# A change to a kernel

A Trainium2 kernel in raw Bass. Each change is traced through the code before it is run; then its result is given, and at the end why.

## The inputs

From the reference program:

~~~python
kernel_name = 'mk_early_fusion_d1_tok_img1024_r4_a58a12'
~~~

The reference program's inputs, by name, type and shape:

~~~text
x: float32 [8, 3, 96, 96]
txt: float32 [8, 128, 256]
L0_tok_W: float32 [256, 768]
L0_tok_b: float32 [256]
L0_attn_w_q: float32 [16, 64, 256]
L0_attn_w_k: float32 [16, 64, 256]
L0_attn_w_v: float32 [16, 64, 256]
L0_attn_w_o: float32 [1024, 256]
L0_ffn_w_gate: float32 [1024, 256]
L0_ffn_w_up: float32 [1024, 256]
L0_ffn_w_down: float32 [256, 1024]
~~~

## The kernel

This version passes the check below. Parts that the changes do not touch are left out, as marked.

~~~python
from contextlib import ExitStack
import numpy as np
import concourse.bass as bass
from concourse import mybir
ALU = mybir.AluOpType
ACT = mybir.ActivationFunctionType
AX = mybir.AxisListType
F32 = mybir.dt.float32
F32R = mybir.dt.float32r
BF16 = mybir.dt.bfloat16
BATCH, CH, IMG = 8, 3, 96
PATCH = 16
GRID = IMG // PATCH
N_IMG = GRID * GRID
N_TXT = 128
T = N_IMG + N_TXT
DIM = 256
HEADS, DH = 16, 64
INNER = 1024
P = 128
UNIT = 2
UNITS = BATCH // UNIT
TILES = 3
UT = UNIT * T
IMG_ROWS = UNIT * N_IMG
ROWS = [IMG_ROWS, P, P]
PAIRS = HEADS // 2
STEPS = UNIT * PAIRS
C2 = DIM // P
EPS = 1e-5
MAGIC = 12582912.0
MASKED = -3.0e38
SCALE = DH ** -0.5
# ... lines 34 to 56 stand in the diff
    def __init__(self):
        self.n = 0
    def next(self):
        self.n += 1
        return self.n
# ... lines 62 to 67 left out
class Kept:
    def __init__(self, nc, ctx):
# ... lines 70 to 72 left out
        self.ident_b = sb("ident_b", [P, P], BF16)
        self.causal_b = sb("causal_b", [P, P], BF16)
        self.causal_img = sb("causal_img", [N_IMG, N_IMG], F32)
# ... lines 76 to 80 left out
        self.wqk_hi = sb("wqk_hi", [P, C2, 2 * HEADS * DH], F32R)
        self.wqk_lo = sb("wqk_lo", [P, C2, 2 * HEADS * DH], F32R)
        self.wv_hi = sb("wv_hi", [P, C2, HEADS * DH], F32R)
        self.wv_lo = sb("wv_lo", [P, C2, HEADS * DH], F32R)
        self.wo_hi = sb("wo_hi", [P, PAIRS, DIM], F32R)
        self.wo_lo = sb("wo_lo", [P, PAIRS, DIM], F32R)
        self.wgu_t = sb("wgu_t", [P, C2, 2 * INNER], BF16)
        self.wd_t = sb("wd_t", [P, INNER // P, DIM], BF16)
        self.w_mean = sb("w_mean", [P, 3], F32)
        self.late = sb("late", [P, 3 * 2048 + 1024], F32)
# ... lines 91 to 98 left out
def prepare(nc, data, kept):
    ctx = ExitStack()
    with ctx:
# ... lines 102 to 105 left out
        ident, ident_b, causal_b, causal_img = kept.ident, kept.ident_b, kept.causal_b, kept.causal_img
        h_all, half_power = kept.h_all, kept.half_power
        ln_stats, ln_mv, ln_rstd = kept.ln_stats, kept.ln_mv, kept.ln_rstd
        GROUPS = 2
        XROWS = BATCH * CH * GRID // GROUPS
# ... lines 111 to 113 left out
        x_t = sb("x_t", [P, 2, CH, BATCH, GRID, GRID], F32)
# ... lines 115 to 148 left out
        with nc.Block() as block:
# ... lines 150 to 164 left out
            def _(act):
# ... lines 166 to 172 left out
                nc.scalar.activation(x_perm[:, 0, :, :].rearrange("r w (a b) -> r a w b", b=PATCH), x_rows[:, 0, :].rearrange(
                    "r (a w b) -> r a w b", a=PATCH, b=PATCH), ACT.Copy).then_inc(x_ordered, 1)
                for n in range(3):
                    act.wait_ge(bank_full, number["tok", n] + 1)
                    nc.scalar.activation(v_tok(tok_t, n), bank_of("tok", n), ACT.Copy).then_inc(act_freed, 1)
                for w in range(1, GRID, 2):
                    act.wait_ge(bank_full, number["x", w] + 1)
                    nc.scalar.activation(x_t[:, 0, :, :, :, w], x_bank(w)[:, 0, :, :, :], ACT.Copy)
                    nc.scalar.activation(x_t[:, 1, :, :, :, w], x_bank(w)[:, 1, :, :, :], ACT.Copy).then_inc(act_freed, 1)
                for n in range(12):
                    act.wait_ge(bank_full, number["qkv", n] + 1)
                    hi, _ = qkv_parts(kept, n)
                    nc.scalar.activation(hi, bank_of("qkv", n), ACT.Copy).then_inc(hi_ready, 1)
# ... lines 186 to 200 left out
            def _(pe):
# ... lines 202 to 209 left out
                for n in range(3):
                    bank = claim("tok", n).rearrange("p (k e r) -> p k e r", k=2, e=2)
                    for k in range(2):
                        half, c = divmod(2 * n + k, CH)
# ... lines 214 to 219 left out
                for w in range(GRID):
                    bank = claim("x", w)[:, 0:2 * GROUPS * XROWS].rearrange("p (k g r) -> p k g r", k=2, g=GROUPS)
# ... lines 222 to 228 left out
                for kind, n, _ in jobs[number["embed", 0]:]:
                    if kind == "embed":
                        bank = claim(kind, n)
                        for k in range(CHUNKS):
                            half, c = divmod(k, CH)
# ... lines 234 to 237 left out
                    else:
                        m, rest = divmod(n, 4)
                        c, g = divmod(rest, 2)
                        bank = claim(kind, n).rearrange("p (r q) -> p r q", q=P)
# ... lines 242 to 246 left out
            def _(dve):
# ... lines 248 to 253 left out
                for w in range(0, GRID, 2):
                    dve.wait_ge(bank_full, number["x", w] + 1)
                    nc.vector.tensor_copy(x_t[:, 0, :, :, :, w], x_bank(w)[:, 0, :, :, :])
                    nc.vector.tensor_copy(x_t[:, 1, :, :, :, w], x_bank(w)[:, 1, :, :, :]).then_inc(dve_freed, 1)
                dve.wait_ge(bias_in, 32)
                nc.vector.tensor_tensor(bias[:, :], bias[:, :], pos_sb[:, :], ALU.add).then_inc(bias_ready, 1)
                def low_part(n):
                    dve.wait_ge(hi_ready, n + 1)
                    hi, lo = qkv_parts(kept, n)
                    nc.vector.tensor_tensor(lo, bank_of("qkv", n), hi.bitcast(F32), ALU.subtract).then_inc(dve_freed, 1)
# ... lines 264 to 294 left out
    def after(self, per_unit, k):
        value = START + self.offset * per_unit + k
        return value if self.register is None else value + self.register * per_unit
# ... lines 298 to 305 left out
def layers(nc, data, kept):
    ctx = ExitStack()
    with ctx:
# ... lines 309 to 314 left out
        ident, ident_b, causal_b, causal_img = kept.ident, kept.ident_b, kept.causal_b, kept.causal_img
# ... lines 316 to 325 left out
        NP, NQ, NT = 3, 3, 3
# ... lines 327 to 334 left out
        y_hi = sb("y_hi", [P, PAIRS, UT], F32R)
        y_lo = sb("y_lo", [P, PAIRS, UT], F32R)
# ... lines 337 to 346 left out
        taken = Count()
# ... lines 348 to 355 left out
        xq_b = late(TILES * DIM // 2).bitcast(BF16).rearrange("p (t k) -> p t k", t=TILES)
        xq_t = late(TILES * DIM // 2).bitcast(BF16).rearrange("p (t c r) -> p t c r", t=TILES, c=C2)
        hid_b = late(INNER // 2).bitcast(BF16)
        hid_t = late(INNER // 2).bitcast(BF16).rearrange("p (j r) -> p j r", r=P)
        N_PROBS, N_PT, N_PTN = NP * 2 * T, NT * 2 * P, NQ * 2 * N_TXT
        probs = kept.late[:, 0:N_PROBS].rearrange("p (b h k) -> p b h k", b=NP, h=2)
        pt_txt = kept.late[:, N_PROBS:N_PROBS + N_PT].rearrange("p (b k) -> p b k", b=NT)
        p_txt_n = kept.late[:, 2 * INNER:2 * INNER + N_PTN].rearrange("p (b h k) -> p b h k", b=NQ, h=2)
        pt_img = late(NT * T)[0:2 * N_IMG, :].rearrange("p (b k) -> p b k", b=NT)
        bank_a = psum("bank_a", [P, BANK])
        bank_d = psum("bank_d", [P, BANK])
        s_ps = psum("s_ps", [P, 2, BANK])
        pt_ps = psum("pt_ps", [P, 2, BANK])
        y_ps = psum("y_ps", [P, 2, BANK])
# ... lines 370 to 372 left out
        turn_ps = y_ps[:, 0, :].bitcast(BF16).rearrange("p (j r) -> p j r", r=P)
# ... lines 374 to 378 left out
        a_full, a_free, d_full, d_free = names("a_full a_free d_full d_free")
        s_full, max_ready, exp_done, inv_ready, p_ready = names("s_full max_ready exp_done inv_ready p_ready")
        pt_full, pt_copied, y_full, y_hi_ready, y_lo_ready = names("pt_full pt_copied y_full y_hi_ready y_lo_ready")
        img_max, img_shifted, img_exp, img_sum, img_inv, img_ready = names(
            "img_max img_shifted img_exp img_sum img_inv img_ready")
        st2_ready, mean2_ready, var2_ready, rstd2_ready, norm_chain, xq_ready = names(
            "st2_ready mean2_ready var2_ready rstd2_ready norm_chain xq_ready")
        xt2_full, xt2_ready, gate_full, relu_done, gate_ready = names("xt2_full xt2_ready gate_full relu_done gate_ready")
        up_full, hid_ready, hid_chain, hid_q_ready, hid_b_ready = names(
            "up_full hid_ready hid_chain hid_q_ready hid_b_ready")
        turn_full, turn_done, down_full, down_done = names("turn_full turn_done down_full down_done")
# ... lines 390 to 394 left out
        TXT = [slice(0, N_TXT), slice(N_IMG, T)]
        IMG_AT = [slice(N_TXT, T), slice(0, N_IMG)]
        TILE_COLS = [slice(N_TXT, N_TXT + IMG_ROWS), slice(0, N_TXT), slice(UT - N_TXT, UT)]
        def of_sample(s, part):
            return slice(s * T + part[s].start, s * T + part[s].stop)
        LAG_T, LAG = 3, 4
        UPS = 2 * TILES
        PLACE = {t: n for n, t in enumerate(TILE_ORDER)}
        PREP_BANKS = [s_ps[:, 0, :], s_ps[:, 1, :], y_ps[:, 0, :], y_ps[:, 1, :], s_ps[:, 0, :], s_ps[:, 1, :]]
# ... lines 404 to 406 left out
        def prepared(n):
            if n < 4:
                m, c = divmod(n, 2)
                return kept.wgu_t[:, c, m * INNER:(m + 1) * INNER]
            return kept.wd_t[:, (n - 4) * 4:(n - 3) * 4, :].rearrange("p j e -> p (j e)")
        with nc.Block() as block:
            @block.sync
            def _(sp):
                def move_values(n):
                    sp.wait_ge(a_free, START + n * A_JOBS + A_AT["v", 0])
                    sp.wait_ge(d_free, START + n * D_JOBS + D_AT["v", 0])
                    sp.wait_ge(y_full, START + n * STEPS)
                    sp.wait_ge(zeroed, 3)
                    for s in range(UNIT):
                        for e in range(2):
                            src = v_img[s * N_IMG:(s + 1) * N_IMG, :].rearrange("p (n e d) -> p n e d", e=2, d=DH)
                            sp.dma_start(v_bd[e * N_IMG:(e + 1) * N_IMG, s, :, e, :], src[:, :, e, :]).then_inc(v_bd_ready, 16)
                def store(n, t):
                    sp.wait_ge(down_done, START + n * TILES + PLACE[t] + 1)
                    rows = h_all[:, n * TILES + t, :]
                    if t == 0:
                        for s in range(UNIT):
                            sp.dma_start(data.out[n * UNIT + s, 0:N_IMG, :], rows[s * N_IMG:(s + 1) * N_IMG, :]).then_inc(stored, 16)
                    else:
                        sp.dma_start(data.out[n * UNIT + t - 1, N_IMG:T, :], rows).then_inc(stored, 16)
                sp.dma_start(wo_nat, data.w_o.rearrange("(r p) c -> p r c", p=P)).then_inc(wo_in, 16)
                sp.sem_inc(v_bd_ready, START)
# ... lines 434 to 443 stand in the diff
            def _(pool):
                def one_pass(unit, last):
                    if last:
                        pool.wait_ge(var2_ready, last.after(1, 1))
# ... lines 448 to 450 left out
                    def image_rows(b):
                        pool.wait_ge(img_inv, unit.after(4, b + 1))
                        nc.gpsimd.tensor_tensor(
                            p_img[:, b, :, :], p_img[:, b, :, :],
                            inv_img[:, b, :].unsqueeze(2).to_broadcast([N_IMG, 8, N_IMG]), ALU.mult).then_inc(img_ready, 1)
                    if not last:
                        pool.wait_ge(wo_hi_ready, 1)
                        nc.gpsimd.tensor_tensor(kept.wo_lo[:, :, :], wo_nat, kept.wo_hi[:, :, :].bitcast(F32),
                                                ALU.subtract).then_inc(wo_parted, 1)
                    for b in range(3):
                        image_rows(b)
                    for j in range(STEPS):
                        pool.wait_ge(inv_ready, unit.after(STEPS, j + 1))
                        pool.wait_ge(pt_full, unit.after(STEPS, max(j + 1 - NQ, 0)))
                        for dst, part in ((p_txt_n, TXT), (p_img_n, IMG_AT)):
                            cols = part[j // PAIRS]
                            ins = nc.gpsimd.tensor_tensor(
                                dst[:, j % NQ, :, :], probs[:, j % NP, :, cols],
                                row_inv[:, j % NP, :].unsqueeze(2).to_broadcast([P, 2, cols.stop - cols.start]), ALU.mult)
                        ins.then_inc(p_ready, 1)
# ... lines 471 to 480 left out
            @block.scalar
            def _(act):
                def one_pass(unit, last):
                    def ffn(kind, t, half):
# ... lines 485 to 494 stand in the diff
                            nc.scalar.activation(gate2[0:n, half, :], s_ps[0:n, 0, :], ACT.Relu).then_inc(relu_done, 1)
                            act.wait_ge(relu_done, last.after(UPS, k + 1))
                            nc.scalar.activation(gate2[0:n, half, :], gate2[0:n, half, :], ACT.Square).then_inc(gate_ready, 1)
                        elif kind == "turn":
                            act.wait_ge(turn_full, last.after(TILES, place + 1))
                            if place > 0:
                                act.wait_ge(down_full, last.after(TILES, place))
                            nc.scalar.activation(hid_t[:, :, 0:n], turn_ps[:, :, 0:n], ACT.Copy).then_inc(turn_done, 1)
                        elif kind == "cast":
                            act.wait_ge(hid_q_ready, last.after(TILES, place + 1))
                            if place > 0:
                                act.wait_ge(turn_full, last.after(TILES, place))
                            nc.scalar.activation(hid_b[0:n, :], hid[0:n, place % 2, :], ACT.Identity,
                                                 bias=magic_neg[0:n, :]).then_inc(hid_b_ready, 1)
                    def between(n):
                        for step in (FFN_PLAN.get(n, []) if last else []):
                            ffn(*step)
                        for step in (PREP_PLAN.get(n, []) if not last else []):
                            prep(*step)
# ... lines 514 to 520 stand in the diff
                            nc.scalar.activation(kept.wo_hi[:, :, :], wo_nat, ACT.Copy).then_inc(wo_hi_ready, 1)
                        elif kind == "abs":
                            act.wait_ge(kept.ffn_in[k], 16)
                            nc.scalar.activation(scratch[k], ffn_nat[:, k, :], ACT.Abs,
                                                 accum_out=abs_sum[:, k:k + 1]).then_inc(abs_ready, 1)
                        elif kind == "quant":
# ... lines 527 to 531 left out
                            nc.scalar.activation(ternary[k], ffn_nat[:, k, :], ACT.Identity, bias=magic_neg[:, :]).then_inc(quant_ready, 1)
                        elif kind == "turn" and k % 2:
                            act.wait_ge(prep_full, k + 1)
                            nc.scalar.activation(prepared(k), PREP_BANKS[k].bitcast(BF16), ACT.Copy).then_inc(prep_act, 1)
                    def img_exps(b):
                        act.wait_ge(img_shifted, unit.after(4, b + 1))
                        nc.scalar.activation(p_img[:, b, :, :], p_img[:, b, :, :], ACT.Exp).then_inc(img_exp, 1)
                    def exps(j):
                        act.wait_ge(max_ready, unit.after(STEPS, j + 1))
                        act.wait_ge(p_ready, unit.after(STEPS, max(j + 1 - NP, 0)))
                        for h in range(2):
                            ins = nc.scalar.activation(
# ... lines 544 to 549 stand in the diff
                        return
                    for c in range(C2):
                        act.wait_ge(d_full, unit.after(D_JOBS, D_AT["x_t", c]))
                        nc.scalar.activation(xt_hi[:, c, :], pt_ps[:, c, 0:UT], ACT.Copy).then_inc(xt_hi_ready, 1)
                    for p in range(PAIRS):
                        act.wait_ge(a_full, unit.after(A_JOBS, A_AT["k", p]))
                        if p == 0:
                            act.wait_ge(s_full, unit.after(STEPS, 0))
                        bank = k_banks[p % 2]
# ... lines 559 to 565 stand in the diff
                            nc.scalar.activation(v_img[:, 0:BANK], bank_a[0:IMG_ROWS, :], ACT.Copy).then_inc(a_free, 1)
                        else:
                            act.wait_ge(y_full, unit.after(STEPS, 0))
                            if not last:
                                act.wait_ge(wo_parted, 1)
# ... lines 571 to 584 stand in the diff
            @block.tensor
            def _(pe):
                def products(out, left, right, first=0, stop=3 * C2):
                    terms = [(c, lh, rh) for c in range(stop // 3) for lh, rh in ((0, 0), (1, 0), (0, 1))]
                    for n, (c, lh, rh) in list(enumerate(terms))[first:]:
                        ins = nc.tensor.matmul(out, left(lh, c), right(rh, c), start=(n == 0), stop=(n == len(terms) - 1))
                    return ins
                x_halves, qk_halves, v_halves = (xt_hi, xt_lo), (kept.wqk_hi, kept.wqk_lo), (kept.wv_hi, kept.wv_lo)
                y_halves, wo_halves = (y_hi, y_lo), (kept.wo_hi, kept.wo_lo)
                def project(of, t, chunks):
# ... lines 595 to 601 stand in the diff
                    for p in chunks:
                        for lh, rh in ((0, 0), (1, 0), (0, 1)):
                            ins = nc.tensor.matmul(bank[0:n, 0:DIM], y_halves[lh][:, p, TILE_COLS[t]], wo_halves[rh][:, p, :],
                                                   start=(p == 0 and lh == rh), stop=(p == PAIRS - 1 and rh == 1))
                    if chunks.stop == PAIRS:
                        ins.then_inc(proj_full, 1)
                def one_pass(unit, last):
# ... lines 609 to 624 stand in the diff
                                for c in range(C2):
                                    ins = nc.tensor.matmul(s_ps[0:n, m, :], xq_t[:, t, c, 0:n], kept.wgu_t[:, c, at:at + BANK],
                                                           start=(c == 0), stop=(c == C2 - 1))
# ... lines 628 to 633 stand in the diff
                            ins.then_inc(turn_full, 1)
                        elif kind == "down":
                            pe.wait_ge(turn_done, last.after(TILES, place + 1))
                            pe.wait_ge(down_done, last.after(TILES, place))
                            for j in range(INNER // P):
                                ins = nc.tensor.matmul(down_ps[0:n, :], hid_t[:, j, 0:n], kept.wd_t[:, j, :],
                                                       start=(j == 0), stop=(j == INNER // P - 1))
                            ins.then_inc(down_full, 1)
                    def prep(kind, k):
                        if kind == "mean":
                            pe.wait_ge(abs_ready, 3)
                            pe.wait_ge(ones_ready, 1)
                            nc.tensor.matmul(y_ps[:, 1, 0:3], ones[:, :], abs_sum[:, :], start=True, stop=True).then_inc(mean_full, 1)
                        elif kind == "turn":
# ... lines 648 to 652 left out
                            bank = PREP_BANKS[k].bitcast(BF16).rearrange("p (r q) -> p r q", q=P)
                            for r in range(8):
# ... lines 655 to 659 left out
                                ins = nc.tensor.transpose(bank[:, r, :], src, ident_b[:, :])
                            ins.then_inc(prep_full, 1)
                    def between(n):
                        if unit and IMG_GAP <= n < IMG_GAP + 4:
                            image_scores(n - IMG_GAP)
                        for step in (FFN_PLAN.get(n, []) if last else []):
                            ffn(*step)
# ... lines 667 to 673 stand in the diff
                        project(last, 0, range(PAIRS // 2))
                    if unit:
                        pe.wait_ge(xh_ready, unit.after(TILES, TILES))
                        pe.wait_ge(pt_copied, unit.after(STEPS, 0))
                        for c in range(C2):
                            for t in range(TILES):
                                ins = nc.tensor.transpose(pt_ps[:, c, TILE_COLS[t]], xh[0:ROWS[t], t, c * P:(c + 1) * P],
                                                          ident[0:ROWS[t], 0:ROWS[t]])
                            ins.then_inc(d_full, 1)
                    if last:
                        project(last, 0, range(PAIRS // 2, PAIRS))
                    if not unit:
                        for n in range(GAPS):
                            between(n)
                        return
                    def taken(kind, job):
                        if kind == "a":
                            pe.wait_ge(a_free, unit.after(A_JOBS, A_AT[job] if job else 0))
                        else:
                            pe.wait_ge(d_free, unit.after(D_JOBS, D_AT[job]))
                    taken("d", ("x_t", C2 - 1))
                    if last:
                        pe.wait_ge(sum2_ready, last.after(TILES, 1))
                    taken("a", None)
                    for p in range(PAIRS):
                        if p >= 2:
                            taken("d", ("q", p - 2))
                        products(q_banks[p % 2][:, 0:UT], lambda h, c: qk_halves[h][:, c, p * P:(p + 1) * P],
                                 lambda h, c: x_halves[h][:, c, :]).then_inc(d_full, 1)
                        if p >= 2:
                            taken("a", ("k", p - 2))
                        at = HEADS * DH + p * P
                        products(k_banks[p % 2][:, 0:UT], lambda h, c: qk_halves[h][:, c, at:at + P],
                                 lambda h, c: x_halves[h][:, c, :]).then_inc(a_full, 1)
                        between(p)
                    def image_scores(b):
                        first = (b % 2) * 4
                        taken("a", ("k", first + 3))
                        taken("d", ("q", PAIRS - 1) if b < 2 else ("img", b - 2))
                        if b == 0 and not last:
                            pe.wait_ge(zeroed, 3)
                        s, bank = b // 2, pt_ps[:, b % 2, :]
                        for n in range(4):
                            ins = nc.tensor.matmul(
                                bank[0:N_IMG, n * IMG_ROWS:(n + 1) * IMG_ROWS], q_t[:, first + n, of_sample(s, IMG_AT)],
                                k_bd[:, first + n, :, of_sample(s, IMG_AT)], start=(n == 0), stop=True, skip_group_check=True)
                        ins.then_inc(d_full, 1)
                    def scores(j):
                        s, p = divmod(j, PAIRS)
                        if j == 0 and last:
                            pe.wait_ge(hid_ready, last.after(UPS, UPS))
                        if j == 0 and not last:
                            pe.wait_ge(prep_dve, 4)
                            pe.wait_ge(prep_act, 3)
                        pe.wait_ge(exp_done, unit.after(STEPS, max(j - 1, 0)))
                        out = s_ps[:, j % 2, 0:2 * T].rearrange("q (h k) -> q h k", h=2)
                        nc.tensor.matmul(out, q_t[:, p, of_sample(s, TXT)], k_bd[:, p, :, s * T:(s + 1) * T],
                                         start=True, stop=False, skip_group_check=True)
                        for h in range(2):
# ... lines 733 to 745 stand in the diff
                            taken("d", ("img", 2 + j))
                        pe.wait_ge(p_ready, unit.after(STEPS, j + 1))
                        pe.wait_ge(pt_copied, unit.after(STEPS, max(j - 1, 0)))
                        pe.wait_ge(img_ready, unit.after(4, j // 4 + 1))
                        bank = pt_ps[:, j % 2, :]
                        for h in range(2):
                            nc.tensor.transpose(bank[:, h * P:(h + 1) * P], p_txt_n[:, j % NQ, h, :], ident[:, :])
                        of_img = bank[0:2 * N_IMG, 2 * P:2 * P + T]
                        nc.tensor.transpose(of_img[:, IMG_AT[s]], p_img[:, j // 4, 2 * (j % 4):2 * (j % 4) + 2, :].rearrange(
                            "q h k -> q (h k)"), ident[0:N_IMG, 0:N_IMG])
                        nc.tensor.transpose(of_img[:, TXT[s]], p_img_n[:, j % NQ, :, :].rearrange(
                            "q h k -> q (h k)"), ident[:, :]).then_inc(pt_full, 1)
                    def values(j):
# ... lines 759 to 766 stand in the diff
                        pe.wait_ge(pt_copied, unit.after(STEPS, j + 1))
                        pe.wait_ge(y_lo_ready, unit.after(STEPS, max(j - 1, 0)))
                        out = y_ps[:, j % 2, :]
                        nc.tensor.matmul(out[:, 0:T], v_bd[:, s, p, :, :].rearrange("k e d -> k (e d)"), pt_img[:, j % NT, :],
                                         start=True, stop=False, skip_group_check=True)
                        for h in range(2):
                            ins = nc.tensor.matmul(out[h * DH:(h + 1) * DH, TXT[s]],
                                                   v_txt[:, s, (2 * p + h) * DH:(2 * p + h + 1) * DH],
# ... lines 775 to 789 stand in the diff
                for_passes(pe, one_pass)
            @block.vector
            def _(dve):
                def one_pass(unit, last):
                    chain = {norm_chain: Count(), hid_chain: Count()}
                    def link(ins, count, per_unit):
                        ins.then_inc(count, 1)
                        dve.wait_ge(count, last.after(per_unit, chain[count].next()))
                    def residual(of, t):
                        n = ROWS[t]
                        dve.wait_ge(proj_full, of.after(TILES, PLACE[t] + 1))
                        nc.vector.tensor_tensor(sum2[0:n, t, :], proj_banks[t][0:n, 0:DIM], h_all[0:n, of.tile(t), :],
                                                ALU.add).then_inc(sum2_ready, 1)
                        dve.wait_ge(sum2_ready, of.after(TILES, PLACE[t] + 1))
                        nc.vector.bn_stats(st2[0:n, t, :], sum2[0:n, t, :]).then_inc(st2_ready, 1)
                    def statistics():
# ... lines 806 to 808 left out
                        nc.vector.tensor_tensor(mv2[:, :, 1], mean_e, mean_o, ALU.subtract)
# ... lines 810 to 815 left out
                    def norm(t):
                        n = ROWS[t]
                        dve.wait_ge(rstd2_ready, last.after(1, 1))
                        am = amax[0:n, t, :]
                        link(nc.vector.tensor_scalar(x2[0:n, t, :], sum2[0:n, t, :], mv2[0:n, t, 0:1], rstd2[0:n, t:t + 1],
                                                     ALU.subtract, ALU.mult), norm_chain, NORM_LINKS)
# ... lines 822 to 828 left out
                        nc.vector.tensor_scalar(xq_b[0:n, t, :], x2[0:n, t, :], -MAGIC, 127.0, ALU.add, ALU.min).then_inc(xq_ready, 1)
# ... lines 830 to 832 left out
                    def ffn(kind, t, half):
                        n, place = ROWS[t], PLACE[t]
                        am, h = amax[0:n, t, :], hid[0:n, place % 2, :]
                        if kind == "up":
# ... lines 837 to 839 left out
                            dve.wait_ge(hid_b_ready, last.after(TILES, max(place - 1, 0)))
                            nc.vector.tensor_tensor(h[:, half * BANK:(half + 1) * BANK], s_ps[0:n, 1, :], gate2[0:n, half, :],
                                                    ALU.mult).then_inc(hid_ready, 1)
                        elif kind == "scale":
                            dve.wait_ge(hid_ready, last.after(UPS, 2 * place + 2))
# ... lines 845 to 850 left out
                        elif kind == "down":
                            dve.wait_ge(down_full, last.after(TILES, place + 1))
                            nc.vector.scalar_tensor_tensor(h_all[0:n, last.tile(t), :], down_ps[0:n, :], am[:, 6:7], sum2[0:n, t, :],
                                                           ALU.mult, ALU.add).then_inc(down_done, 1)
                    def prep(kind, k):
                        if kind == "turn":
# ... lines 857 to 860 left out
                        if kind == "quant":
# ... lines 862 to 869 left out
                        nc.vector.tensor_scalar(w_mean[:, :], y_ps[:, 1, 0:3], 1.0 / (INNER * DIM), EPS,
# ... lines 871 to 876 left out
                    def between(n):
                        if unit and IMG_GAP <= n < IMG_GAP + 4:
                            image_shift(n - IMG_GAP)
                        for t in (NORM_PLAN.get(n, []) if last else []):
                            norm(t)
                        for step in (FFN_PLAN.get(n, []) if last else []):
                            ffn(*step)
                        for step in (PREP_PLAN.get(n, []) if not last else []):
                            prep(*step)
# ... lines 886 to 894 stand in the diff
                            nc.vector.tensor_scalar(
                                xh[0:n, t, :], h_all[0:n, unit.tile(t), :], ln_mv[0:n, unit.tile(t), 0:1],
                                ln_rstd[0:n, bass.ds(unit.tile(t), 1)], ALU.subtract, ALU.mult).then_inc(xh_ready, 1)
                    if last:
                        residual(last, 2)
                    if not unit:
                        residual(last, 0)
                        statistics()
                        for n in range(GAPS):
                            between(n)
                        return
                    for c in range(C2):
                        dve.wait_ge(xt_hi_ready, unit.after(C2, c + 1))
                        nc.vector.tensor_tensor(xt_lo[:, c, :], pt_ps[:, c, 0:UT], xt_hi[:, c, :].bitcast(F32),
                                                ALU.subtract).then_inc(d_free, 1)
# ... lines 910 to 912 left out
                    def image_shift(b):
                        dve.wait_ge(d_full, unit.after(D_JOBS, D_AT["img", b]))
                        s_img = pt_ps[0:N_IMG, b % 2, 0:8 * N_IMG].rearrange("q (h k) -> q h k", h=8)
                        nc.vector.tensor_tensor(p_img[:, b, :, :], s_img,
                                                causal_img[:, :].unsqueeze(1).to_broadcast([N_IMG, 8, N_IMG]),
                                                ALU.add).then_inc(d_free, 1)
                        dve.wait_ge(d_free, unit.after(D_JOBS, D_AT["img", b]))
                        nc.vector.tensor_reduce(neg_img[:, b, :], p_img[:, b, :, :], AX.X, ALU.max, negate=True).then_inc(img_max, 1)
                        dve.wait_ge(img_max, unit.after(4, b + 1))
                        nc.vector.tensor_tensor(p_img[:, b, :, :], p_img[:, b, :, :],
                                                neg_img[:, b, :].unsqueeze(2).to_broadcast([N_IMG, 8, N_IMG]),
# ... lines 924 to 929 left out
                    def row_max(j):
                        dve.wait_ge(s_full, unit.after(STEPS, j + 1))
                        nc.vector.tensor_reduce(neg_max[:, j % NP, :], s_ps[:, j % 2, 0:2 * T].rearrange(
                            "q (h k) -> q h k", h=2), AX.X, ALU.max, negate=True).then_inc(max_ready, 1)
# ... lines 934 to 944 stand in the diff
                            dve.wait_ge(v_bd_ready, unit.after(64, 0))
                            nc.vector.tensor_copy(v_img[:, BANK:2 * BANK], bank_d[0:IMG_ROWS, :]).then_inc(d_free, 1)
                        else:
                            if not last:
# ... lines 949 to 971 stand in the diff
                nc.vector.memset(magic_neg[:, :], -MAGIC).then_inc(ones_ready, 1)
                for count in (d_free, xh_ready, sum2_ready, img_max, img_shifted, img_sum, img_inv, max_ready, inv_ready,
                              pt_copied, y_lo_ready, st2_ready, var2_ready, norm_chain, xq_ready, hid_ready, hid_chain,
                              hid_q_ready, down_done):
# ... lines 976 to 979 left out
def positions():
    half = DIM // 2
    powers = np.float32(2.0) * np.arange(half, dtype=np.float32) / np.float32(half)
    w = np.power(10000.0, powers.astype(np.float64)).astype(np.float32).astype(np.float64)
    return np.stack([np.sin(w), np.cos(w)], axis=1).reshape(1, DIM).astype(np.float32)
def kernel(**inputs):
# ... lines 986 to 992 left out
    out = nc.dram_tensor("out_dram", (BATCH, T, DIM), F32, kind="ExternalOutput").ap()
# ... lines 994 to 996 left out
~~~

## The check

Each version is built for the chip and then run in the instruction-level simulator with its race detector on. The run must end, and the outputs must be finite and agree with the reference within bounds. A version can fail by a data race, a semaphore race, a deadlock, NaN or inf, wrong values, a read of memory that it has not written, or a refusal by the build. The simulator fills memory that was never written with NaN and refuses most reads of bytes that still belong to an earlier tile.

## Change 1, to the kernel above

~~~diff
--- before.py
+++ after.py
@@ -34,23 +34,24 @@
 BANK = 512
 START = 1
 TILE_ORDER = (1, 2, 0)
-A_ORDER = [("k", p) for p in range(PAIRS)] + [("v", t) for t in TILE_ORDER]
+V_ORDER = (0, 1, 2)
+A_ORDER = [("k", p) for p in range(PAIRS)] + [("v", t) for t in V_ORDER]
 D_ORDER = ([("x_t", c) for c in range(C2)] + [("q", p) for p in range(PAIRS)]
-           + [("img", 0), ("v", TILE_ORDER[0]), ("img", 1), ("img", 2), ("v", TILE_ORDER[1]), ("img", 3), ("v", TILE_ORDER[2])])
+           + [("img", 0), ("v", V_ORDER[0]), ("img", 1), ("img", 2), ("v", V_ORDER[1]), ("img", 3), ("v", V_ORDER[2])])
 A_JOBS, D_JOBS = len(A_ORDER), len(D_ORDER)
 A_AT = {job: n + 1 for n, job in enumerate(A_ORDER)}
 D_AT = {job: n + 1 for n, job in enumerate(D_ORDER)}
 GAPS = PAIRS + 2 * TILES
 IMG_GAP = PAIRS
-EARLY = {GAPS - 3 + j: j for j in range(3)}
-FFN_PLAN = {3: [("x_t", 0, 0), ("up", 1, 0)], 4: [("up", 1, 1), ("scale", 1, 0)], 5: [("up", 2, 0), ("cast", 1, 0)],
-            6: [("up", 2, 1), ("scale", 2, 0), ("turn", 1, 0)], 7: [("up", 0, 0), ("cast", 2, 0), ("down", 1, 0)],
-            8: [("up", 0, 1), ("scale", 0, 0), ("turn", 2, 0)], 9: [("down", 2, 0), ("cast", 0, 0)], 10: [("turn", 0, 0)],
-            11: [("down", 0, 0)]}
+EARLY = {GAPS - 4 + j: j for j in range(4)}
+FFN_PLAN = {2: [("x_t", 1, 0)], 3: [("up", 1, 0), ("x_t", 2, 0)], 4: [("up", 1, 1), ("x_t", 0, 0)],
+            5: [("up", 2, 0), ("scale", 1, 0)], 6: [("up", 2, 1), ("cast", 1, 0)],
+            7: [("up", 0, 0), ("scale", 2, 0), ("turn", 1, 0)], 8: [("up", 0, 1), ("cast", 2, 0), ("scale", 0, 0), ("down", 1, 0)],
+            9: [("turn", 2, 0)], 10: [("down", 2, 0), ("cast", 0, 0)], 11: [("turn", 0, 0)], 12: [("down", 0, 0)]}
 NORM_PLAN = {0: [1], 1: [2], 2: [0]}
 PREP_PLAN = {0: [("wo", 0), ("abs", 0)], 1: [("abs", 1)], 2: [("abs", 2)], 3: [("mean", 0), ("quant", 0)],
-             5: [("quant", 1), ("turn", 0)], 6: [("turn", 1)], 7: [("quant", 2), ("turn", 2)], 8: [("turn", 3)],
-             9: [("turn", 4)], 10: [("turn", 5)]}
+             4: [("quant", 1)], 5: [("turn", 0)], 6: [("quant", 2), ("turn", 1)], 7: [("turn", 2), ("turn", 3)],
+             8: [("turn", 4)], 9: [("turn", 5)]}
 NORM_LINKS = 2 + 7 * TILES
 HID_LINKS = 4 * TILES
 class Count:
@@ -434,10 +435,10 @@
                 for n in range(UNITS + 1):
                     if n > 0:
                         store(n - 1, 1)
-                        store(n - 1, 2)
                     if n < UNITS:
                         move_values(n)
                     if n > 0:
+                        store(n - 1, 2)
                         store(n - 1, 0)
                 sp.wait_ge(stored, 16 * 4 * UNITS)
             @block.gpsimd
@@ -485,10 +486,8 @@
                         n, place = ROWS[t], PLACE[t]
                         k = 2 * place + half
                         if kind == "x_t":
-                            act.wait_ge(xt2_full, last.after(1, 1))
-                            for t in range(TILES):
-                                ins = nc.scalar.activation(xq_t[:, t, :, 0:ROWS[t]], turn_ps[:, C2 * t:C2 * (t + 1), 0:ROWS[t]], ACT.Copy)
-                            ins.then_inc(xt2_ready, 1)
+                            act.wait_ge(xt2_full, last.after(TILES, place + 1))
+                            nc.scalar.activation(xq_t[:, t, :, 0:n], turn_ps[:, C2 * t:C2 * (t + 1), 0:n], ACT.Copy).then_inc(xt2_ready, 1)
                         elif kind == "up":
                             act.wait_ge(gate_full, last.after(UPS, k + 1))
                             act.wait_ge(hid_ready, last.after(UPS, max(k - 1, 0)))
@@ -514,7 +513,7 @@
                         if unit and IMG_GAP < n <= IMG_GAP + 4:
                             img_exps(n - IMG_GAP - 1)
                         if unit and n in EARLY:
-                            exps(EARLY[n])
+                            attend(EARLY[n])
                     def prep(kind, k):
                         if kind == "wo":
                             act.wait_ge(wo_in, 16)
@@ -544,6 +543,14 @@
                                 probs[:, j % NP, h, :], s_ps[:, j % 2, h * T:(h + 1) * T], ACT.Exp,
                                 bias=neg_max[:, j % NP, h:h + 1], accum_out=row_sum[:, j % NP, h:h + 1])
                         ins.then_inc(exp_done, 1)
+                    def attend(j):
+                        if j > LAG:
+                            k = j - LAG - 1
+                            s, p = divmod(k, PAIRS)
+                            act.wait_ge(y_full, unit.after(STEPS, k + 1))
+                            nc.scalar.activation(y_hi[:, p, s * T:(s + 1) * T], y_ps[:, k % 2, 0:T], ACT.Copy).then_inc(y_hi_ready, 1)
+                        if j < STEPS:
+                            exps(j)
                     if not unit:
                         for n in range(GAPS):
                             between(n)
@@ -559,7 +566,7 @@
                         nc.scalar.activation(k_bd[0:DH, p, 0, :], bank[0:DH, 0:UT], ACT.Copy)
                         nc.scalar.activation(k_bd[DH:P, p, 1, :], bank[DH:P, 0:UT], ACT.Copy).then_inc(a_free, 1)
                         between(p)
-                    for n, t in enumerate(TILE_ORDER):
+                    for n, t in enumerate(V_ORDER):
                         act.wait_ge(a_full, unit.after(A_JOBS, A_AT["v", t]))
                         if t == 0:
                             act.wait_ge(v_bd_ready, unit.after(64, 0))
@@ -571,14 +578,8 @@
                             nc.scalar.activation(v_txt[:, t - 1, 0:BANK], bank_a[:, :], ACT.Copy).then_inc(a_free, 1)
                         between(PAIRS + 2 * n)
                         between(PAIRS + 2 * n + 1)
-                    for j in range(len(EARLY), STEPS + LAG):
-                        if j < STEPS:
-                            exps(j)
-                        if j >= LAG:
-                            k = j - LAG
-                            s, p = divmod(k, PAIRS)
-                            act.wait_ge(y_full, unit.after(STEPS, k + 1))
-                            nc.scalar.activation(y_hi[:, p, s * T:(s + 1) * T], y_ps[:, k % 2, 0:T], ACT.Copy).then_inc(y_hi_ready, 1)
+                    for j in range(len(EARLY), STEPS + LAG + 1):
+                        attend(j)
                 for count in (a_free, xt_hi_ready, img_exp, exp_done, y_hi_ready, xt2_ready, relu_done, gate_ready, hid_b_ready, turn_done):
                     act.sem_inc(count, START)
                 for_passes(act, one_pass)
@@ -595,7 +596,7 @@
                     n, bank = ROWS[t], proj_banks[t]
                     if chunks.start == 0:
                         if t == 1:
-                            pe.wait_ge(d_free, of.after(D_JOBS, D_AT["v", 0]))
+                            pe.wait_ge(d_free, of.after(D_JOBS, D_JOBS))
                         else:
                             pe.wait_ge(exp_done, of.after(STEPS, STEPS))
                     pe.wait_ge(y_lo_ready, of.after(STEPS, chunks.stop if t == 1 else PAIRS + chunks.stop))
@@ -609,16 +610,14 @@
                     def ffn(kind, t, half):
                         n, place = ROWS[t], PLACE[t]
                         if kind == "x_t":
-                            pe.wait_ge(xq_ready, last.after(TILES, TILES))
-                            for t in range(TILES):
-                                for c in range(C2):
-                                    ins = nc.tensor.transpose(turn_ps[:, C2 * t + c, 0:ROWS[t]], xq_b[0:ROWS[t], t, c * P:(c + 1) * P],
-                                                              ident_b[0:ROWS[t], 0:ROWS[t]])
+                            pe.wait_ge(xq_ready, last.after(TILES, place + 1))
+                            pe.wait_ge(xt2_ready, last.after(TILES, place))
+                            for c in range(C2):
+                                ins = nc.tensor.transpose(turn_ps[:, C2 * t + c, 0:n], xq_b[0:n, t, c * P:(c + 1) * P], ident_b[0:n, 0:n])
                             ins.then_inc(xt2_full, 1)
                         elif kind == "up":
                             k = 2 * place + half
-                            if k == 0:
-                                pe.wait_ge(xt2_ready, last.after(1, 1))
+                            pe.wait_ge(xt2_ready, last.after(TILES, place + 1))
                             for m, free, full in ((0, relu_done, gate_full), (1, hid_ready, up_full)):
                                 pe.wait_ge(free, last.after(UPS, k))
                                 at = m * INNER + half * BANK
@@ -628,6 +627,8 @@
                                 ins.then_inc(full, 1)
                         elif kind == "turn":
                             pe.wait_ge(hid_b_ready, last.after(TILES, place + 1))
+                            if place == 0:
+                                pe.wait_ge(xt2_ready, last.after(TILES, TILES))
                             pe.wait_ge(turn_done, last.after(TILES, place))
                             for j in range(INNER // P):
                                 ins = nc.tensor.transpose(turn_ps[:, j, 0:n], hid_b[0:n, j * P:(j + 1) * P], ident_b[0:n, 0:n])
@@ -667,7 +668,7 @@
                         for step in (PREP_PLAN.get(n, []) if not last else []):
                             prep(*step)
                         if unit and n in EARLY:
-                            scores(EARLY[n])
+                            attend(EARLY[n])
                     if last:
                         project(last, 2, range(PAIRS - 1))
                         project(last, 2, range(PAIRS - 1, PAIRS))
@@ -733,13 +734,6 @@
                             ins = nc.tensor.matmul(out[:, h, TXT[s]], ident_b[:, :], causal_b[:, :],
                                                    start=False, stop=(h == 1), skip_group_check=True)
                         ins.then_inc(s_full, 1)
-                    for n, t in enumerate(TILE_ORDER):
-                        for half in range(2):
-                            kind, bank, full = (("a", bank_a, a_full), ("d", bank_d, d_full))[half]
-                            taken(kind, ("v", TILE_ORDER[n - 1]) if n > 0 else (("q" if half else "k"), PAIRS - 2))
-                            products(bank[0:ROWS[t], :], lambda h, c: x_halves[h][:, c, TILE_COLS[t]],
-                                     lambda h, c: v_halves[h][:, c, half * BANK:(half + 1) * BANK]).then_inc(full, 1)
-                            between(PAIRS + 2 * n + half)
                     def transposes(j):
                         s, p = divmod(j, PAIRS)
                         if j < 2:
@@ -759,8 +753,8 @@
                         s, p = divmod(j, PAIRS)
                         if j == 0:
                             pe.wait_ge(v_bd_ready, unit.after(64, 64))
-                            taken("a", ("v", 0))
-                            taken("d", ("v", 0))
+                            taken("a", A_ORDER[-1])
+                            taken("d", D_ORDER[-1])
                             if last:
                                 pe.wait_ge(turn_done, last.after(TILES, TILES))
                                 pe.wait_ge(down_done, last.after(TILES, TILES))
@@ -775,15 +769,24 @@
                                                    pt_txt[:, j % NT, h * P:(h + 1) * P],
                                                    start=False, stop=True, skip_group_check=True)
                         ins.then_inc(y_full, 1)
-                    for j in range(len(EARLY), STEPS + LAG):
+                    def attend(j):
                         if j < STEPS:
                             scores(j)
-                        if j < STEPS + LAG_T:
+                        if LAG_T <= j < STEPS + LAG_T:
                             transposes(j - LAG_T)
                         if j == STEPS + LAG_T - 1:
                             project(unit, 1, range(PAIRS // 2))
                         if j >= LAG:
                             values(j - LAG)
+                    for n, t in enumerate(V_ORDER):
+                        for half in range(2):
+                            kind, bank, full = (("a", bank_a, a_full), ("d", bank_d, d_full))[half]
+                            taken(kind, ("v", V_ORDER[n - 1]) if n > 0 else (("q" if half else "k"), PAIRS - 2))
+                            products(bank[0:ROWS[t], :], lambda h, c: x_halves[h][:, c, TILE_COLS[t]],
+                                     lambda h, c: v_halves[h][:, c, half * BANK:(half + 1) * BANK]).then_inc(full, 1)
+                            between(PAIRS + 2 * n + half)
+                    for j in range(len(EARLY), STEPS + LAG):
+                        attend(j)
                     project(unit, 1, range(PAIRS // 2, PAIRS))
                 for count in (a_full, d_full, proj_full, s_full, pt_full, y_full, xt2_full, gate_full, up_full, turn_full, down_full):
                     pe.sem_inc(count, START)
@@ -886,9 +889,7 @@
                         if unit and IMG_GAP + 2 <= n < IMG_GAP + 6:
                             image_sum(n - IMG_GAP - 2)
                         if unit and n in EARLY:
-                            row_max(EARLY[n])
-                            if EARLY[n] > 0:
-                                row_inverse(EARLY[n] - 1)
+                            attend(EARLY[n])
                     if unit:
                         for t in range(TILES):
                             n = ROWS[t]
@@ -934,11 +935,28 @@
                     def row_inverse(j):
                         dve.wait_ge(exp_done, unit.after(STEPS, j + 1))
                         nc.vector.reciprocal(row_inv[:, j % NP, :], row_sum[:, j % NP, :]).then_inc(inv_ready, 1)
+                    def attend(j):
+                        if j < STEPS:
+                            row_max(j)
+                        if 0 < j <= STEPS:
+                            row_inverse(j - 1)
+                        if LAG_T <= j < STEPS + LAG_T:
+                            k = j - LAG_T
+                            dve.wait_ge(pt_full, unit.after(STEPS, k + 1))
+                            dve.wait_ge(y_full, unit.after(STEPS, max(k + 1 - NT, 0)))
+                            nc.vector.tensor_copy(pt_txt[:, k % NT, :], pt_ps[:, k % 2, 0:2 * P])
+                            nc.vector.tensor_copy(pt_img[:, k % NT, :], pt_ps[0:2 * N_IMG, k % 2, 2 * P:2 * P + T]).then_inc(pt_copied, 1)
+                        if j > LAG:
+                            k = j - LAG - 1
+                            s, p = divmod(k, PAIRS)
+                            dve.wait_ge(y_hi_ready, unit.after(STEPS, k + 1))
+                            nc.vector.tensor_tensor(y_lo[:, p, s * T:(s + 1) * T], y_ps[:, k % 2, 0:T],
+                                                    y_hi[:, p, s * T:(s + 1) * T].bitcast(F32), ALU.subtract).then_inc(y_lo_ready, 1)
                     for p in range(PAIRS):
                         dve.wait_ge(d_full, unit.after(D_JOBS, D_AT["q", p]))
                         nc.vector.tensor_scalar(q_t[:, p, :], q_banks[p % 2][:, 0:UT], SCALE, None, ALU.mult).then_inc(d_free, 1)
                         between(p)
-                    for n, t in enumerate(TILE_ORDER):
+                    for n, t in enumerate(V_ORDER):
                         between(PAIRS + 2 * n)
                         dve.wait_ge(d_full, unit.after(D_JOBS, D_AT["v", t]))
                         if t == 0:
@@ -949,23 +967,8 @@
                                 dve.wait_ge(wo_parted, 1)
                             nc.vector.tensor_copy(v_txt[:, t - 1, BANK:2 * BANK], bank_d[:, :]).then_inc(d_free, 1)
                         between(PAIRS + 2 * n + 1)
-                    for j in range(len(EARLY), STEPS + LAG):
-                        if j < STEPS:
-                            row_max(j)
-                        if j < STEPS + 1:
-                            row_inverse(j - 1)
-                        if j < STEPS + LAG_T:
-                            k = j - LAG_T
-                            dve.wait_ge(pt_full, unit.after(STEPS, k + 1))
-                            dve.wait_ge(y_full, unit.after(STEPS, max(k + 1 - NT, 0)))
-                            nc.vector.tensor_copy(pt_txt[:, k % NT, :], pt_ps[:, k % 2, 0:2 * P])
-                            nc.vector.tensor_copy(pt_img[:, k % NT, :], pt_ps[0:2 * N_IMG, k % 2, 2 * P:2 * P + T]).then_inc(pt_copied, 1)
-                        if j >= LAG:
-                            k = j - LAG
-                            s, p = divmod(k, PAIRS)
-                            dve.wait_ge(y_hi_ready, unit.after(STEPS, k + 1))
-                            nc.vector.tensor_tensor(y_lo[:, p, s * T:(s + 1) * T], y_ps[:, k % 2, 0:T],
-                                                    y_hi[:, p, s * T:(s + 1) * T].bitcast(F32), ALU.subtract).then_inc(y_lo_ready, 1)
+                    for j in range(len(EARLY), STEPS + LAG + 1):
+                        attend(j)
                     residual(unit, 1)
                 nc.vector.memset(st2[64:P, 0, :], 0.0)
                 nc.vector.memset(ones[:, :], 1.0)
~~~

### Trace

1. Hunks in order.
 - Constants: V_ORDER (0,1,2) replaces TILE_ORDER in A_ORDER and D_ORDER. EARLY becomes {10:0, 11:1, 12:2, 13:3} (GAPS = 14). FFN_PLAN and PREP_PLAN are re-timed.
 - sync: `store(n - 1, 2)` moves behind `move_values(n)`.
 - scalar: "x_t" is per tile (xq_t, turn_ps, xt2_ready); new `attend` (exps, y_hi) with y lag 5; V_ORDER.
 - tensor: `project` for t == 1 waits for d_free at D_JOBS; "x_t" per tile; "up" waits on xt2_ready; "turn" adds a wait; `attend` is defined before the V loop; `values(0)` waits on A_ORDER[-1], D_ORDER[-1].
 - vector: `attend`, y_lo lag 5, V_ORDER.

2. Numbering. A_JOBS = 11: k 1..8, v0 9, v1 10, v2 11. D_JOBS = 17: x_t 1,2; q 3..10; img0 11; v0 12; img1 13; img2 14; v1 15; img3 16; v2 17. IMG_GAP = 8. The tensor engine's V loop gives: v0 bank_a, bank_d, with between(8) between the halves. So a(v0), between(8): image_scores(0) = d 11, then d v0 = 12, between(9): img1 = 13. n=1: a v1, between(10): img2 = 14 and attend(0), then d v1 = 15, between(11): img3 = 16, attend(1). n=2: a v2, between(12): attend(2), d v2 = 17, between(13): attend(3). The d_full order matches D_ORDER.

3. Vector d_free order: between(8): image_shift(0) = 11; v0 = 12; between(9): img1 = 13; between(10): img2 = 14, then attend(0); v1 = 15; between(11): img3 = 16, attend(1); between(12): attend(2); v2 = 17; between(13): attend(3). This also matches.

4. Does Python bind `attend` in time? Tensor: `between` runs inside the p loop for n 0..7, where n in EARLY is false; `attend`, `values`, `transposes` are defined before the V loop. Vector: `attend` is defined before the p loop. Scalar: defined before `if not unit`. With unit None, `unit and ...` is short-circuited.

5. Could the early attends deadlock? attend(2): scores(2) waits exp_done 1; scalar does exps(0) in between(10) after a_free v1, max_ready from vector attend(0). Vector attend(0) runs before d v1: row_max(0) needs s_full 1, tensor between(10). Fine. attend(3) on tensor: scores(3) waits exp_done 2, then transposes(0), with `LAG_T <= j` true.
 transposes(0): j < 2 gives taken("d", ("img", 2)), satisfied by vector between(10). p_ready 1: pool needs inv_ready 1 and the first image_rows(0..2). inv_ready 1 comes from vector attend(1) in between(11), which needs exp_done 1.

6. Does image_rows(2) depend on vector work behind attend(3)? Pool issues image_rows 0, 1, 2 before p_ready(0). They need img_inv 1..3. Vector image_sum(b) runs in between(10+b), so image_sum(2) is in between(12). The image inverse lines are unseen in place, but image_sum(n - IMG_GAP - 2) is inside between and precedes attend. img_sum(2) needs img_exp 3: scalar img_exps(2) in between(11) (n - 9). Scalar's between(12) comes after a v2 free. Now vector between(12): image_sum(2), attend(2): row_max(2) needs s_full 3, issued by tensor between(12) before d v2. row_inverse(1) needs exp_done 2, scalar exps(1) in between(11). Then v2 d_full 17; tensor issues it after attend(2). Then between(13): image_sum(3), row_max(3) needs s_full 4, which tensor issues before transposes(0). row_inverse(2) needs exp_done 3. Then vector waits pt_full 1, given by tensor transposes(0), which needs p_ready 1. No cycle.
 Scalar exps(3) in between(13): p_ready max(3+1-3,0)=1. Pool p_ready 1 needs pt_full max(1-3,0)=0. Fine. img_exps(3) is in between(12).
 transposes waits img_ready at 1 for j<4. The fourth image_rows sits in unseen pool lines, unchanged.

7. Are the pt_ps banks free for transposes(0)? Bank 0 is used by img0 and img2; img2's read is d_free 14, waited. transposes(1) waits ("img",3). Does pt_ps overlap anything else, such as v banks? bank_a/bank_d are separate. pt_img and pt_txt are in kept.late, as p_txt_n: columns 2*INNER = 2048 onward. These alias weight buffers or FFN temporaries in late.

8. What lives in late during a last pass? The start of `late()` is left out, but probs spans 0..3*2*164 = N_PROBS. T = 36+128 = 164; N_PROBS = 984; N_PT = 768, to 1752. p_txt_n is 2048..2048+768 = 2816. `probs` and pt_txt lie in the first 2048 columns, which may hold `gate2` or `hid`. hid is `[.., 2, INNER]`, gate2 `[.., 2, BANK]`. If hid took 0:2048, then probs overlaps hid slot 0 (columns 0..1023), pt_txt (984..1751) overlaps both slots, and p_txt_n at 2*INNER overlaps gate2 (2048..3071). That explains the choice of 2*INNER.

9. Does the new schedule write those while hid is still read? FFN_PLAN: cast of tile 0 (place 2, slot 0) is at gap 10, reading hid slot 0. Cast tile 2 (place 1, slot 1) at gap 8. Scalar exps(0) runs in between(10) after ffn("cast",0,0) on the same engine: `for step in FFN_PLAN` precedes `n in EARLY`. exps(0) writes probs slot 0, columns 0..327, a write after a read on scalar. The write follows in-order issue, and exps(0) waits on max_ready and p_ready. Previously EARLY began at gap 11 with cast at 9.10. That order closes on the vector chain too. pt_txt (984..1751) is first written at gap 13 behind `pt_full`, hence behind p_ready, inv_ready and exp_done 1; scalar's strict FIFO puts the tile 0 cast before that. p_txt_n waits on inv_ready 1, issued by vector after its last gate2 read in up(0,1) at gap 8. In the first pass, scores(0) waits prep_dve 4 and prep_act 3. PREP turns end at gap 9, so weight data under probs is already transposed.

11. FFN order by hand.
 - PE gap 2: x_t(1) waits xq_ready 1; vector norm(1) is at gap 0. Gap 3: up(1,0) waits xt2_ready 1, x_t(2) waits xq 2 and xt2_ready 1, so PE and scalar never meet in turn_ps. x_t(0) at gap 4 waits xq 3, from norm(0) at gap 2.
 - up(0,0) on vector, gap 7, waits hid_b_ready 1 (cast(1), scalar gap 6). cast(1) needs scale(1), vector gap 5.
 - turn(1), PE gap 7, waits hid_b 1 and xt2_ready 3. down(1) at gap 8 needs scalar turn at gap 7.
 - turn(0) at gap 11 needs cast at gap 10; down(0) at gap 12 needs turn_done 3 and down_done 2 (vector gap 10).
 xt2 counts are 3 per pass on every increment and wait.

12. The steady loop at j = 10. PE: scores(10) needs exp_done 9; transposes(7) needs p_ready 8, pt_copied 6; values(6) needs pt_copied 7, which vector gives at its trip 9 (k = 6; k = 7 at trip 10 gives 8), and y_lo_ready 5, from k = 4 at vector trip 9. Scalar trip 10: y_full 6, from values(5) at PE trip 9. Vector trip 10: y_hi_ready 6, from scalar trip 10. No loop closes. y_ps bank k%2 is rewritten by values(k+2), which waits y_lo_ready k+1. Last: PE trip 19 values(15), scalar and vector trip 20 take k = 15; row_inverse stops at j = 16.

13. V order. Scalar and vector write v_img at t = 0 after v_bd_ready of the previous pass; for v_txt, scalar waits y_full, and both wait wo_parted in the first pass. `values(0)` waits A_JOBS and D_JOBS, so both v_txt tiles are in. SP's move waits y_full, and store(n-1,2) behind it only waits on down at gap 10. `project` on tile 1 waits D_JOBS = 17, the last bank_d evacuation.

14. Prep order: the plan now lists quant(2) ahead of turn(1) at gap 6. Does ternary[2] share bytes with ternary[0]? The deciding lines of `ternary` and the PE waits are left out, so no fault can be stated.

15. Weighing: the riskiest new access is probs slot 0 written at gap 10 over possible hid bytes; scalar's FIFO after the cast closes it. Every traced chain resolves; the remainder is the unseen aliasing of ternary. The forecast is a pass.

Verdict before the run: it passes the check (chance of passing: 79 in 100).

### Result

The version failed with a data race.

~~~text
RaceCondition: Single-core race (core 0)
WRITE(late) without proper synchronization with prior op READ(late) which is Activation instruction #151, but this WRITE is only synchronized with Activation instructions through #149.
Prior Instruction I-980 : ACT Activation wait:S[turn_full]>=R[Activation_tmp_885] out=[dt.bfloat16@late_set+10752:[[14336, 72], [1, 1024]]] in=[dt.float32@late_set:[[7168, 72], [1, 1024]], dt.float32@magic_neg_set:[[1, 72], [1, 1]], 1, 0] func=ActivationFunctionType.Identity  update:S[hid_b_ready]++1
Current Instruction I-989 : ACT Activation wait:S[p_ready]>=R[Activation_tmp_848] out=[dt.float32@late_set:[[7168, 128], [1, 164]], dt.float32@row_sum_set:[[6, 128], [1, 1]]] in=[dt.float32@s_ps_set:[[1024, 128], [1, 164]], dt.float32@neg_max_set:[[6, 128], [1, 1]], 1, 0] func=ActivationFunctionType.Exp 
~~~

## Trying a fix

The READ is the "cast" Identity of the last tile: 72 rows, 1024 columns from column 0 of `late`, which is slot 0 of `hid`. The WRITE is the first Exp of `exps(0)`, 164 columns from column 0, `probs` slot 0. The change moves ("cast", 0, 0) to gap 10, and the new `EARLY` puts `exps(0)` in the same gap, so no PE "turn" has yet passed that cast's completion back to ACT. Waits on `max_ready` and `p_ready` do not cover it: `scores(0)` waits on `hid_ready` only. Step 9 took issue order on ACT for completion. A repair can wait for the third `hid_b_ready` of `last` before `exps(0)`. Placed there, both planned gaps stay, and `pt_txt` writes inherit the order through `exp_done`.

~~~diff
--- before.py
+++ after.py
@@ -550,4 +550,6 @@
                             act.wait_ge(y_full, unit.after(STEPS, k + 1))
                             nc.scalar.activation(y_hi[:, p, s * T:(s + 1) * T], y_ps[:, k % 2, 0:T], ACT.Copy).then_inc(y_hi_ready, 1)
+                        if j == 0 and last:
+                            act.wait_ge(hid_b_ready, last.after(TILES, TILES))
                         if j < STEPS:
                             exps(j)
~~~

The third cast increments `hid_b_ready` just before this wait on the same engine, so the count is always reached and no cycle arises. The next increment comes in a later pass, after the wait. When `last` is absent the guard skips it. Later `probs` writes follow on ACT, and `pt_txt` on the vector engine follows `exp_done`. The residual risk is a second race over left-out `late` views or the re-timed FFN steps, first exposed once this one is gone. Chance of passing: 84 in 100.

The patched version passed the check.

The pass confirms that this one wait closes the reported race, and the check found no second fault behind it; the patched version was not run on a chip. It cures the fault and keeps both gaps, giving up only any start of `exps(0)` before the cast completes. The same wait in `scores(0)` could serve instead; it was not tried. "`scores(0)` waits on `hid_ready` only" is false: `pe.wait_ge(exp_done, ...)` follows, for earlier passes' counts.

## Why change 1 failed

The deciding rule comes from the message: on ScalarE, issue order alone does not synchronise an activation's write with an earlier activation's read. Before the change, `turn(0)` stood at gap 10 and `scores(0)` at gap 11, so the tensor engine's wait for the cast reached `exps(0)` through `s_full` and `max_ready`.

Chip harm is unclear: the Trainium skill's ScalarE page says back-to-back ACTIVATEs overlap by about 93 ns, while the stale data that its VectorE page records for two instructions of one engine come from a read after a write, and this pair is a write after a read. `img_exps(1)` also stands between the two.

The trace in hindsight. Step 9 went wrong. It found the right pair and the right bytes, then closed it with "The write follows in-order issue". The kernel itself argues otherwise: `relu_done` is awaited between two activations of the same engine, there for a read after a write.

Step 9 also noted that `EARLY` used to begin at gap 11, but did not ask which wait had carried the cast to `exps(0)`. The old and new `FFN_PLAN` and `EARLY` show it: `turn(0)` went from one gap before `scores(0)` to one gap after. Step 9's "That order closes on the vector chain too" is false if it means the new order of the cast and `exps(0)`, because nothing behind `max_ready` 1 waits for the cast.

The `pt_txt` closure in step 9 leans on FIFO too, but behind the awaited `exp_done` 1, whose increment sits on a later activation than the cast, so it holds. Another one existed in the failing version: the tensor engine's `turn(0)` at gap 11 waits for `hid_b_ready` 3 before `transposes(0)` at gap 13 raises `pt_full`. The `p_txt_n` closure likewise rests on an awaited count, `inv_ready` 1, which the vector engine raises after its last `gate2` read. If `gate2` lies under it, as step 8 supposes from lines that are left out, the wait on `hid_ready` at `UPS` in `scores(0)` supports it too, reaching `inv_ready` 1 through `s_full`, `max_ready` and `exp_done`.

Step 15 repeated the false closure as its main reason.

To carry over. When a schedule change moves the first write of an aliased buffer ahead of another engine's job, check whether that job's wait was what ordered an earlier same-engine read. On ScalarE here, queue order alone does not satisfy the race detector.
